# A change to a kernel

A Trainium2 kernel in Tile for eight cores. Each change is traced through the code before it is run; then its result is given, and at the end why.

## The inputs

From the reference program:

~~~python
kernel_name = 'mk_adaln_d1_jaxref_r8_fa9763'
~~~

The reference program's inputs, by name, type and shape, before any split over the cores:

~~~text
L0_attn_x: bfloat16 [1, 2048, 128]
L0_attn_w_qkv: bfloat16 [128, 16, 192]
L0_attn_b_qkv: bfloat16 [16, 192]
L0_attn_w_out: bfloat16 [16, 64, 128]
L0_attn_b_out: bfloat16 [128]
L0_ffn_Wg: bfloat16 [128, 8]
L0_ffn_bg: bfloat16 [8]
L0_ffn_W1: bfloat16 [8, 128, 512]
L0_ffn_b1: bfloat16 [8, 512]
L0_ffn_W2: bfloat16 [8, 512, 128]
L0_ffn_b2: bfloat16 [8, 128]
L0_c: bfloat16 [1, 128]
L0_wmod: bfloat16 [128, 768]
~~~

## The kernel

This version passes the check below. Lines that stand in the diff are not repeated here, as marked.

~~~python
import math
import ml_dtypes
import numpy as np
import concourse.bass as bass
import concourse.tile as tile
from concourse import mybir
F32 = mybir.dt.float32
BF16 = mybir.dt.bfloat16
ALU = mybir.AluOpType
ACTF = mybir.ActivationFunctionType
AX = mybir.AxisListType
PSUM = bass.MemoryType.PSUM
S, D, H, DH = 2048, 128, 16, 64
E, HF = 8, 512
NCH = 4
SCALE = 1.0 / math.sqrt(192.0)
GROUP = [list(range(8))]
def input_shard_spec():
    return {}
def _bf(a):
    return np.asarray(a, dtype=np.float32).astype(ml_dtypes.bfloat16)
def _rope_tables():
    inv = 1.0 / 10000.0 ** (np.arange(0, DH, 2, dtype=np.float32) / DH)
    fr = np.arange(S, dtype=np.float32)[:, None] * inv[None, :]
    cos, sin = np.cos(fr).T, np.sin(fr).T
    c = np.concatenate([cos] * 4, 0)
    s = np.concatenate([-sin, sin] * 2, 0)
    return np.stack([c, s], 0)
def _slope8(h):
    return 8.0 * 2.0 ** (-0.5 * (h + 1))
def _near_table():
    k = np.arange(128, dtype=np.float64)[:, None]
    q = np.arange(128, dtype=np.float64)[None, :]
    out = np.zeros((8, 128, 4, 128))
    for r in range(8):
        for d in range(3):
            a = k - q - 128 * d
            e = np.where(a <= 0, np.exp(_slope8(r) * np.minimum(a, 0.0)), 0.0)
            out[r, :, d, :] = e
        out[r, :, 3, :] = (k <= q)
    return out
def _far_table():
    p = np.arange(128, dtype=np.float64)[:, None]
    m = np.arange(-14, 2, dtype=np.float64)[None, :]
    return np.stack([np.exp(_slope8(8 + r) * (128 * m + p - 128)) for r in range(8)], 0)
def kernel(tc, ins, outs):
    nc = tc.nc
    out = outs[0]
    x = ins["L0_attn_x"][0, :, :]
    wqkv, bqkv = ins["L0_attn_w_qkv"], ins["L0_attn_b_qkv"]
    wout, bout = ins["L0_attn_w_out"], ins["L0_attn_b_out"]
    Wg, bg = ins["L0_ffn_Wg"], ins["L0_ffn_bg"]
    W1, b1, W2, b2 = ins["L0_ffn_W1"], ins["L0_ffn_b1"], ins["L0_ffn_W2"], ins["L0_ffn_b2"]
    cvec, wmod = ins["L0_c"], ins["L0_wmod"]
    rope_d = nc.inline_tensor(_bf(_rope_tables()), name="rope_tab")
    near_d = nc.inline_tensor(_bf(_near_table()), name="near_tab")
    far_d = nc.inline_tensor(_far_table().astype(np.float32), name="far_tab")
    ident_d = nc.inline_tensor(_bf(np.eye(128)), name="ident_tab")
    ET = mybir.EngineType
    with (
        tc.sbuf_pool(name="cst", bufs=1) as cst,
        tc.sbuf_pool(name="wk", bufs=2) as wk,
        tc.sbuf_pool(name="pp", bufs=1) as pp,
        tc.psum_pool(name="ps_s", bufs=2) as ps_s,
# ... lines 65 to 129 stand in the diff
                inc = cc.remote_dma_broadcast_einops(dst[:], src[:], remote_sem=recv, **pattern)
                cc.wait_inc(recv, inc, acquire=[dst[:]])
# ... lines 132 to 151 stand in the diff
            nc.vector.reciprocal(sc[:], sc[:])
            sil = cst.tile([128, 1], BF16, name="sil")
            nc.vector.tensor_tensor(sil[:], sc[:], cT[:], op=ALU.mult)
            pm = ps_w.tile([128, 8], F32, name="pm", tag="w")
            for j, i in enumerate((0, 1, 3, 4)):
                nc.tensor.matmul(
                    pm[:, j : j + 1], wm[:, 128 * i : 128 * i + 128], sil[:], start=True, stop=True
                )
            modc = cst.tile([128, 4], F32, name="modc")
# ... lines 161 to 186 stand in the diff
            nc.vector.tensor_copy(wrot[:, :, :, 32:64], wq4[:, 0:2, :, 0:32])
            wpk = cst.tile([128, 3, 2, 64], BF16, name="wpk")
            nc.vector.tensor_copy(wpk[:], wq4)
            bpk = cst.tile([1, 5, 2, 64], BF16, name="bpk")
            b4 = brow[:].rearrange("a h (s f) -> a s h f", s=3)
            nc.vector.tensor_copy(bpk[:, 0:3, :, :], b4)
            nc.vector.tensor_copy(bpk[:, 3:5, :, 0:32], b4[:, 0:2, :, 32:64])
            nc.vector.tensor_copy(bpk[:, 3:5, :, 32:64], b4[:, 0:2, :, 0:32])
            pbc = ps_w.tile([128, 8], F32, name="pbc", tag="w")
            for s in range(5):
                nc.tensor.matmul(
                    pbc[:, s : s + 1], bpk[:, s, :, :].rearrange("a h f -> a (h f)"), one1[:],
                    start=True, stop=True,
# ... lines 200 to 248 stand in the diff
                    nc.tensor.matmul(
                        pv[:, t, :, :].rearrange("p h f -> p (h f)"), h[:, 128 * t : 128 * t + 128],
# ... lines 251 to 257 stand in the diff
                    vt = pp.tile([128, nkt, 65], BF16, name=f"vs{c2}", tag=f"vs{hh}", bufs=2)
                    for cc in range((nkt + 3) // 4):
                        n = min(4, nkt - 4 * cc)
                        o = 14 - 2 * c2 + 4 * cc
                        nc.gpsimd.tensor_tensor(
                            vt[:, 4 * cc : 4 * cc + n, :], va[cc][:, 0:n, 1, :],
                            far[:, o : o + n].unsqueeze(2).broadcast_to([128, n, 65]), op=ALU.mult,
                        )
                    vs[c2] = vt
                yield
            class Chunk:
                pass
            chunks = []
            def make_chunk(c):
                ck = Chunk()
                ck.c = c
                Q0 = 4 * c
                units = []
                for kt in range(max(0, Q0 - 2), Q0 + 4):
                    for qt in range(max(kt, Q0), min(kt + 2, Q0 + 3) + 1):
                        units.append((0, kt, qt))
                for kt in range(Q0 + 4):
                    for qt in range(max(kt, Q0), Q0 + 4):
                        units.append((1, kt, qt))
                ck.groups = [units[i : i + 8] for i in range(0, len(units), 8)]
                ck.left = {}
                for u in units:
                    key = (u[0], u[2])
                    ck.left[key] = ck.left.get(key, 0) + 1
                ck.av = None
                ck.first = [True, True]
                return ck
            def runs(group, bank):
                res, i = [], 0
                while i < len(group):
                    h, kt, qt = group[i]
                    n = 1
                    while (
                        i + n < len(group)
                        and group[i + n] == (h, kt, qt + n)
                        and not (bank and (i + n) % 4 == 0)
                    ):
                        n += 1
                    res.append((i, h, kt, qt, n))
                    i += n
                return res
            def scores(ck, group):
                c = ck.c
                sp = ps_s.tile([128, 8, 128], F32, name="sp", tag="sp")
                for o, h, kt, qt, n in runs(group, True):
                    qq = qt - 4 * c
                    nc.tensor.matmul(
                        sp[:, o : o + n, :].rearrange("p a b -> p (a b)"),
                        kz[h][kt // 4][:, 128 * (kt % 4) : 128 * (kt % 4) + 128],
                        qT[c][:, 128 * qq : 128 * (qq + n)],
                        start=True, stop=True,
                    )
                n = len(group)
                pt = pp.tile([128, 8, 128], BF16, name="P", tag="P", bufs=6)
                nc.scalar.activation(pt[:, 0:n, :], sp[:, 0:n, :], ACTF.Exp, scale=SCALE)
                return pt
            def masks(ck, group, pt):
                for o, h, kt, qt, n in runs(group, False):
                    if h == 0:
                        d0 = qt - kt
                        nc.vector.tensor_tensor(
                            pt[:, o : o + n, :], pt[:, o : o + n, :], near[:, d0 : d0 + n, :],
                            op=ALU.mult,
                        )
                    elif kt == qt:
                        nc.vector.tensor_tensor(
                            pt[:, o, :], pt[:, o, :], near[:, 3, :], op=ALU.mult
                        )
            def values(ck, group, pt):
                c = ck.c
                if ck.av is None:
                    ck.av = [
                        ps_av.tile([128, 2, 2, 65], F32, name=f"av{hh}", tag=f"av{hh}")
                        for hh in range(2)
                    ]
                for o, (h, kt, qt) in enumerate(group):
                    hh, j = (qt - 4 * c) // 2, qt % 2
                    ck.left[(h, qt)] -= 1
                    rhs = va[kt // 4][:, kt % 4, 0, :] if h == 0 else vs[qt // 2][:, kt, :]
                    nc.tensor.matmul(
                        ck.av[hh][:, j, h, :], pt[:, o, :], rhs,
# ... lines 344 to 349 stand in the diff
                for hh in range(2):
                    rc = wk.tile([128, 2, 2], F32, name="rc", tag="rc")
                    nc.vector.reciprocal(rc[:], ck.av[hh][:, :, :, 64])
                    on = wk.tile([128, 2, 2, 64], BF16, name="on", tag="on")
                    nc.vector.tensor_tensor(
                        on[:], ck.av[hh][:, :, :, 0:64],
                        rc[:].unsqueeze(3).broadcast_to([128, 2, 2, 64]), op=ALU.mult,
                    )
                    for j in range(2):
                        nc.tensor.transpose(
                            pt2[:, 2 * hh + j, :], on[:, j, :, :].rearrange("p h f -> p (h f)"), ident[:]
                        )
                nc.vector.tensor_scalar(
                    a2a_in[c // 2][:, 4 * (c % 2) : 4 * (c % 2) + 4, :], pt2[:], bcol[:, 2:3], None,
                    op0=ALU.add,
# ... lines 365 to 370 stand in the diff
                nc.gpsimd.tensor_tensor(
                    wos[:], wo[:], gate[:, 0:1, :].broadcast_to([128, 8, 128]), op=ALU.mult
                )
                xb = cst.tile([128, 2, 128], F32, name="xb")
                gb0 = cst.tile([128, 128], F32, name="gb0")
                nc.gpsimd.tensor_tensor(gb0[:], bo_bc[:], gate[:, 0, :], op=ALU.mult)
                nc.gpsimd.tensor_tensor(
                    xb[:], xo[:], gb0[:].unsqueeze(1).broadcast_to([128, 2, 128]), op=ALU.add
                )
                b1f = cst.tile([128, E, 4], F32, name="b1f")
                nc.gpsimd.tensor_copy(b1f[:], b1c[:])
                nb1 = cst.tile([128, E, 4], F32, name="nb1")
                nc.gpsimd.tensor_scalar(nb1[:], b1c[:], -1.0, None, op0=ALU.mult)
                b1z = cst.tile([128, ND, 4, 8], BF16, name="b1z")
                nc.gpsimd.memset(b1z[:], 0.0)
                for e in range(ND):
                    nc.gpsimd.tensor_copy(b1z[:, e, :, e], b1c[:, e, :])
                late.update(wos=wos, xb=xb, b1f=b1f, nb1=nb1, b1z=b1z)
            ND = 5
            def const_rows():
                pc_ = ps_w.tile([8, 128], F32, name="pc_", tag="w")
                for i in range(4 * ND):
                    e, k = divmod(i, 4)
                    nc.tensor.matmul(
                        pc_[:], late["b1z"][:, e, k, :], w2[e // 4][:, e % 4, k, :],
                        start=i == 0, stop=i == 4 * ND - 1,
                    )
                yield
                cr = cst.tile([8, 128], BF16, name="cr")
                nc.vector.tensor_tensor(cr[:], pc_[:], b2t[:], op=ALU.add)
                late["cr"] = cr
                yield
            def ffn(pc):
                po = ps_w.tile([128, 128], F32, name="po", tag="w")
                for r in range(8):
                    nc.tensor.matmul(
                        po[:], a2a_out[pc][:, r, :], late["wos"][:, r, :], start=r == 0, stop=r == 7
                    )
                yield
                x1 = wk.tile([128, 128], F32, name="x1", tag="x1")
                nc.vector.tensor_tensor(x1[:], po[:], late["xb"][:, pc, :], op=ALU.add)
                st2 = wk.tile([128, 6], F32, name="st2", tag="st2")
                mv2 = wk.tile([128, 2], F32, name="mv2", tag="mv2")
                nc.vector.bn_stats(st2[:], x1[:])
                nc.vector.bn_aggr(mv2[:], st2[:])
                yield
                rs2 = wk.tile([128, 1], F32, name="rs2", tag="rs2")
                ln_rstd(rs2[:], mv2[:, 1:2])
                yield
                xh2 = wk.tile([128, 128], BF16, name="xh2", tag="xh2")
                nc.vector.tensor_scalar(
                    xh2[:], x1[:], mv2[:, 0:1], rs2[:, 0:1], op0=ALU.subtract, op1=ALU.mult
                )
                pt = ps_w.tile([128, 128], BF16, name="pt3", tag="w")
                nc.tensor.transpose(pt[:], xh2[:], ident[:])
                yield
                h2 = wk.tile([128, 128], BF16, name="h2", tag="h2")
                nc.vector.tensor_scalar(
# ... lines 429 to 443 stand in the diff
                            late["nb1"][:, e, :].unsqueeze(2).broadcast_to([128, 4, 128]), op=ALU.max,
                        )
                    else:
                        for k in range(4):
# ... lines 448 to 516 stand in the diff
                        try:
                            next(fillers[0])
# ... lines 519 to 548 stand in the diff
~~~

## The check

Each version is built for the chip and then run in the instruction-level simulator with its race detector on. The run must end, and the outputs must be finite and agree with the reference within bounds. A version can fail by a data race, a semaphore race, a deadlock, NaN or inf, wrong values, a read of memory that it has not written, or a refusal by the build. The simulator fills memory that was never written with NaN and refuses most reads of bytes that still belong to an earlier tile. Tile gives a tile its slot at its first write; tiles of one tag take their slots in the order in which the code first writes them, while other ready work may be reordered; a deadlock over slots is found when the kernel is built.

## Change 1, to the kernel above

~~~diff
--- before.py
+++ after.py
@@ -65,65 +65,82 @@
         tc.psum_pool(name="ps_av", bufs=1) as ps_av,
         tc.psum_pool(name="ps_w", bufs=2) as ps_w,
     ):
-        nc.scalar.preload_act_table_set("natural_log_exp_and_others")
-        pid = nc.sync.partition_id()
         cT = cst.tile([128, 1], BF16, name="cT")
         wm = cst.tile([128, 768], BF16, name="wm")
         ident = cst.tile([128, 128], BF16, name="ident")
+        x0 = cst.tile([128, 4, 128], BF16, name="x0")
         xo = cst.tile([128, 2, 128], BF16, name="xo")
         wq = cst.tile([128, 2, 192], BF16, name="wq")
         brow = cst.tile([1, 2, 192], BF16, name="brow")
         rope = [cst.tile([128, 2, 512], BF16, name=f"rope{c}") for c in range(NCH)]
         near = cst.tile([128, 4, 128], BF16, name="near")
         far = cst.tile([128, 16], F32, name="far")
+        wo = cst.tile([128, 8, 128], BF16, name="wo")
+        bo_bc = cst.tile([128, 128], BF16, name="bo_bc")
+        b1c = cst.tile([128, E, 4], BF16, name="b1c")
+        b2t = cst.tile([8, 128], BF16, name="b2t")
+        wg = cst.tile([128, 8], BF16, name="wg")
+        bg_bc = cst.tile([128, 8], BF16, name="bg_bc")
+        w1 = [cst.tile([128, 4, HF], BF16, name=f"w1_{i}") for i in range(2)]
+        w2 = [cst.tile([128, 4, 4, 128], BF16, name=f"w2_{i}") for i in range(2)]
         def load_rope(c):
-            nc.sync.dma_start(
+            return nc.sync.dma_start(
                 out=rope[c][:], in_=rope_d[:, :, 512 * c : 512 * (c + 1)].rearrange("s p t -> p s t")
             )
-        nc.scalar.dma_start(out=cT[:], in_=cvec[0:1, :].rearrange("a d -> d a"))
-        nc.scalar.dma_start(out=wm[:], in_=wmod[:, :])
-        nc.scalar.dma_start(out=ident[:], in_=ident_d[:, :])
-        for pc in range(2):
-            nc.sync.dma_start(out=xo[:, pc, :], in_=x[bass.ds(pid * 128 + 1024 * pc, 128), :])
-        wsplit = wqkv.rearrange("d (a r) f -> r d a f", a=2)
-        nc.sync.dma_start(
-            out=wq[:], in_=wsplit[bass.ds(pid, 1), :, :, :].rearrange("r d a f -> (r d) a f")
-        )
-        bsplit = bqkv.rearrange("(a r) f -> r a f", a=2)
-        nc.sync.dma_start(out=brow[:], in_=bsplit[bass.ds(pid, 1), :, :])
-        load_rope(0)
-        nc.sync.dma_start(
-            out=near[:], in_=near_d[bass.ds(pid, 1), :, :, :].rearrange("a p d q -> p (a d) q")
-        )
-        nc.sync.dma_start(out=far[:], in_=far_d[bass.ds(pid, 1), :, :].rearrange("a p m -> p (a m)"))
-        for c in range(1, NCH):
-            load_rope(c)
-        wo = cst.tile([128, 8, 128], BF16, name="wo")
-        nc.sync.dma_start(out=wo[0:64, :, :], in_=wout[0:8, :, :].rearrange("r d m -> d r m"))
-        nc.sync.dma_start(out=wo[64:128, :, :], in_=wout[8:16, :, :].rearrange("r d m -> d r m"))
-        bo_bc = cst.tile([128, 128], BF16, name="bo_bc")
-        nc.sync.dma_start(out=bo_bc[:], in_=bout[:].partition_broadcast(128))
-        b1c = cst.tile([128, E, 4], BF16, name="b1c")
-        nc.sync.dma_start(out=b1c[:], in_=b1[:, :].rearrange("e (p c) -> p e c", c=4))
-        b2t = cst.tile([8, 128], BF16, name="b2t")
-        nc.sync.dma_start(out=b2t[:], in_=b2[:, :])
-        wg = cst.tile([128, 8], BF16, name="wg")
-        nc.sync.dma_start(out=wg[:], in_=Wg[:, :])
-        bg_bc = cst.tile([128, 8], BF16, name="bg_bc")
-        nc.sync.dma_start(out=bg_bc[:], in_=bg[:].partition_broadcast(128))
-        w1 = [cst.tile([128, 4, HF], BF16, name=f"w1_{i}") for i in range(2)]
-        w2 = [cst.tile([128, 4, 4, 128], BF16, name=f"w2_{i}") for i in range(2)]
-        for i in range(2):
-            nc.sync.dma_start(out=w1[i][:], in_=W1[4 * i : 4 * i + 4, :, :].rearrange("e d h -> d e h"))
+        def loads():
+            nc.scalar.dma_start(out=x0[:], in_=x[0:512, :].rearrange("(p t) d -> p t d", t=4))
+            nc.scalar.dma_start(out=cT[:], in_=cvec[0:1, :].rearrange("a d -> d a"))
+            nc.scalar.dma_start(out=wm[:], in_=wmod[:, :])
+            nc.scalar.preload_act_table_set("natural_log_exp_and_others")
+            nc.sync.dma_start(out=ident[:], in_=ident_d[:, :])
+            pid = nc.sync.partition_id()
+            for pc in range(2):
+                nc.sync.dma_start(out=xo[:, pc, :], in_=x[bass.ds(pid * 128 + 1024 * pc, 128), :])
+            wsplit = wqkv.rearrange("d (a r) f -> r d a f", a=2)
             nc.sync.dma_start(
-                out=w2[i][:], in_=W2[4 * i : 4 * i + 4, :, :].rearrange("e (p c) d -> p e c d", c=4)
+                out=wq[:], in_=wsplit[bass.ds(pid, 1), :, :, :].rearrange("r d a f -> (r d) a f")
             )
+            bsplit = bqkv.rearrange("(a r) f -> r a f", a=2)
+            nc.sync.dma_start(out=brow[:], in_=bsplit[bass.ds(pid, 1), :, :])
+            load_rope(0)
+            nc.sync.dma_start(
+                out=near[:], in_=near_d[bass.ds(pid, 1), :, :, :].rearrange("a p d q -> p (a d) q")
+            )
+            nc.sync.dma_start(
+                out=far[:], in_=far_d[bass.ds(pid, 1), :, :].rearrange("a p m -> p (a m)")
+            )
+        def late_loads(after):
+            def behind(d):
+                tc.add_manual_dep(
+                    d.ins, after.ins.name,
+                    mybir.DependencyInfo(mybir.DependencyClass.Sync, mybir.DependencyReason.DATA),
+                    reason="bulk loads follow the gather",
+                )
+            for c in range(1, NCH):
+                d = load_rope(c)
+                if c == 3:
+                    behind(d)
+            behind(nc.sync.dma_start(out=wo[0:64, :, :], in_=wout[0:8, :, :].rearrange("r d m -> d r m")))
+            nc.sync.dma_start(out=wo[64:128, :, :], in_=wout[8:16, :, :].rearrange("r d m -> d r m"))
+            nc.sync.dma_start(out=bo_bc[:], in_=bout[:].partition_broadcast(128))
+            nc.sync.dma_start(out=b1c[:], in_=b1[:, :].rearrange("e (p c) -> p e c", c=4))
+            nc.sync.dma_start(out=b2t[:], in_=b2[:, :])
+            nc.sync.dma_start(out=wg[:], in_=Wg[:, :])
+            nc.sync.dma_start(out=bg_bc[:], in_=bg[:].partition_broadcast(128))
+            for i in range(2):
+                behind(nc.sync.dma_start(
+                    out=w1[i][:], in_=W1[4 * i : 4 * i + 4, :, :].rearrange("e d h -> d e h")
+                ))
+                behind(nc.sync.dma_start(
+                    out=w2[i][:], in_=W2[4 * i : 4 * i + 4, :, :].rearrange("e (p c) d -> p e c d", c=4)
+                ))
         a2a_in = [cst.tile([128, 8, 128], BF16, name=f"a2a_in{i}") for i in range(2)]
         a2a_out = [cst.tile([128, 8, 128], BF16, name=f"a2a_out{i}") for i in range(2)]
         fin_in = [cst.tile([128, 128], BF16, name=f"fin_in{i}") for i in range(2)]
         fin_out = [cst.tile([128, 8, 128], BF16, name=f"fin_out{i}") for i in range(2)]
-        h_in = [cst.tile([128, 128], BF16, name=f"h_in{i}") for i in range(2)]
-        hT = [cst.tile([128, 8, 128], BF16, name=f"hT{i}") for i in range(2)]
+        h_in = cst.tile([128, 2, 128], BF16, name="h_in")
+        hT0 = cst.tile([128, 512], BF16, name="hT0")
+        hT = cst.tile([128, 2, 8, 128], BF16, name="hT")
         def spread(dst, src, pattern):
             with tc.collective(replica_groups=GROUP, shared_outs=[dst[:]], sems=1) as cc:
                 (recv,) = cc.sems
@@ -132,20 +149,23 @@
         GATHER = dict(repeat="R p f -> S p R f")
         SWAP = dict(rearrange="R p S f -> S p R f")
         eps = cst.tile([128, 1], F32, name="eps")
-        nc.gpsimd.memset(eps[:], 1e-5)
         one1 = cst.tile([1, 1], BF16, name="one1")
-        nc.gpsimd.memset(one1[:], 1.0)
         kz = [[cst.tile([128, 512], BF16, name=f"kz{h}_{c}") for c in range(NCH)] for h in range(2)]
         qT = [cst.tile([128, 512], BF16, name=f"qT{c}") for c in range(NCH)]
         va = [cst.tile([128, 4, 2, 65], BF16, name=f"va{c}") for c in range(NCH)]
-        for c in range(NCH):
-            nc.gpsimd.memset(kz[0][c][64:128, :], 0.0)
-            nc.gpsimd.memset(kz[1][c][0:64, :], 0.0)
-            nc.gpsimd.memset(va[c][:, :, :, 64:65], 1.0)
+        def clears():
+            nc.gpsimd.memset(eps[:], 1e-5)
+            nc.gpsimd.memset(one1[:], 1.0)
+            for c in range(NCH):
+                nc.gpsimd.memset(kz[0][c][64:128, :], 0.0)
+                nc.gpsimd.memset(kz[1][c][0:64, :], 0.0)
+                nc.gpsimd.memset(va[c][:, :, :, 64:65], 1.0)
         def ln_rstd(rs, var):
             nc.scalar.activation(rs, var, ACTF.Ln, bias=eps[:, 0:1])
             nc.scalar.activation(rs, rs, ACTF.Exp, scale=-0.5)
-        with tc.manual_schedule(engines={ET.PE, ET.Activation, ET.DVE}):
+        with tc.manual_schedule(engines={ET.PE, ET.Activation, ET.DVE, ET.SP, ET.Pool}):
+            loads()
+            clears()
             sc = cst.tile([128, 1], F32, name="sc")
             nc.scalar.activation(sc[:], cT[:], ACTF.Exp, scale=-1.0)
             nc.vector.tensor_scalar(sc[:], sc[:], 1.0, None, op0=ALU.add)
@@ -161,26 +181,45 @@
             nc.vector.tensor_copy(modc[:], pm[:, 0:4])
             m1 = modc[:].rearrange("p (a b) -> p a b", b=2)[:, :, 1]
             nc.vector.tensor_scalar(m1, m1, 1.0, None, op0=ALU.add)
-            st = cst.tile([128, 2, 6], F32, name="st")
-            mv = cst.tile([128, 2, 2], F32, name="mv")
-            rs = cst.tile([128, 2], F32, name="rs")
-            for t in range(2):
-                nc.vector.bn_stats(st[:, t, :], xo[:, t, :])
-                nc.vector.bn_aggr(mv[:, t, :], st[:, t, :])
-            ln_rstd(rs[:], mv[:, :, 1])
-            xh = cst.tile([128, 2, 128], BF16, name="xh")
-            for t in range(2):
+            wide = ps_s.tile([128, 8, 128], F32, name="wide", tag="sp")
+            def spin(n, cols=128):
+                for _ in range(n):
+                    nc.tensor.matmul(
+                        wide[:, 0, :][:, 0:cols], ident[:], ident[:, 0:cols], start=True, stop=True
+                    )
+            def norm(src, n, dst):
+                st = cst.tile([128, n, 6], F32, name=f"st{n}")
+                mv = cst.tile([128, n, 2], F32, name=f"mv{n}")
+                rs = cst.tile([128, n], F32, name=f"rs{n}")
+                xh = cst.tile([128, n, 128], BF16, name=f"xh{n}")
+                for t in range(n):
+                    nc.vector.bn_stats(st[:, t, :], src[:, t, :])
+                for t in range(n):
+                    nc.vector.bn_aggr(mv[:, t, :], st[:, t, :])
+                ln_rstd(rs[:], mv[:, :, 1])
+                yield
+                pt = ps_w.tile([128, n, 128], BF16, name=f"pt{n}", tag="w")
+                for t in range(n):
+                    nc.vector.tensor_scalar(
+                        xh[:, t, :], src[:, t, :], mv[:, t, 0:1], rs[:, t : t + 1],
+                        op0=ALU.subtract, op1=ALU.mult,
+                    )
+                    nc.tensor.transpose(pt[:, t, :], xh[:, t, :], ident[:])
+                yield
                 nc.vector.tensor_scalar(
-                    xh[:, t, :], xo[:, t, :], mv[:, t, 0:1], rs[:, t : t + 1],
-                    op0=ALU.subtract, op1=ALU.mult,
-                )
-                pt = ps_w.tile([128, 128], BF16, name="pt", tag="w")
-                nc.tensor.transpose(pt[:], xh[:, t, :], ident[:])
-                nc.vector.tensor_scalar(
-                    h_in[t][:], pt[:], modc[:, 1:2], modc[:, 0:1], op0=ALU.mult, op1=ALU.add
-                )
-            for t in range(2):
-                spread(hT[t], h_in[t], GATHER)
+                    dst, pt[:], modc[:, 1:2], modc[:, 0:1], op0=ALU.mult, op1=ALU.add
+                )
+                yield
+            spin(28)
+            n4 = norm(x0, 4, hT0[:].rearrange("d (p t) -> d t p", t=4))
+            n2 = norm(xo, 2, h_in[:])
+            next(n4)
+            next(n2)
+            next(n4)
+            next(n2)
+            next(n4)
+            next(n2)
+            spread(hT, h_in, dict(repeat="R p c f -> S p c R f"))
             wrot = cst.tile([128, 2, 2, 64], BF16, name="wrot")
             wq4 = wq[:].rearrange("d h (s f) -> d s h f", s=3)
             nc.vector.tensor_copy(wrot[:, :, :, 0:32], wq4[:, 0:2, :, 32:64])
@@ -200,49 +239,60 @@
                 )
             bcol = cst.tile([128, 5], F32, name="bcol")
             nc.vector.tensor_copy(bcol[:], pbc[:, 0:5])
-            sil_bc = cst.tile([128, 128], BF16, name="sil_bc")
-            nc.vector.tensor_copy(sil_bc[:], sil[:].broadcast_to([128, 128]))
-            pg = ps_w.tile([128, 2, 128], F32, name="pg", tag="w")
-            nc.tensor.matmul(pg[:, 0, :], sil_bc[:], wm[:, 256:384], start=True, stop=True)
-            nc.tensor.matmul(pg[:, 1, :], sil_bc[:], wm[:, 640:768], start=True, stop=True)
             gate = cst.tile([128, 2, 128], F32, name="gate")
-            gsg = cst.tile([128, 2, 128], F32, name="gsg")
-            nc.vector.tensor_scalar(gsg[:], pg[:], 0.0, 2.0, op0=ALU.is_ge, op1=ALU.mult)
-            nc.vector.tensor_scalar(gsg[:], gsg[:], -1.0, None, op0=ALU.add)
-            nc.vector.tensor_tensor(gate[:], pg[:], gsg[:], op=ALU.mult)
-            nc.vector.scalar_tensor_tensor(
-                gate[:], gate[:], 0.25, gsg[:], op0=ALU.max, op1=ALU.mult
-            )
+            def gates():
+                sil_bc = cst.tile([128, 128], BF16, name="sil_bc")
+                nc.vector.tensor_copy(sil_bc[:], sil[:].broadcast_to([128, 128]))
+                pg = ps_w.tile([128, 2, 128], F32, name="pg", tag="w")
+                nc.tensor.matmul(pg[:, 0, :], sil_bc[:], wm[:, 256:384], start=True, stop=True)
+                nc.tensor.matmul(pg[:, 1, :], sil_bc[:], wm[:, 640:768], start=True, stop=True)
+                gsg = cst.tile([128, 2, 128], F32, name="gsg")
+                nc.vector.tensor_scalar(gsg[:], pg[:], 0.0, 2.0, op0=ALU.is_ge, op1=ALU.mult)
+                nc.vector.tensor_scalar(gsg[:], gsg[:], -1.0, None, op0=ALU.add)
+                nc.vector.tensor_tensor(gate[:], pg[:], gsg[:], op=ALU.mult)
+                nc.vector.scalar_tensor_tensor(
+                    gate[:], gate[:], 0.25, gsg[:], op0=ALU.max, op1=ALU.mult
+                )
             vs = {}
             def prep(c):
-                h = hT[c // 2][:, 4 * (c % 2) : 4 * (c % 2) + 4, :].rearrange("p a b -> p (a b)")
+                h = (
+                    hT0[:] if c == 0 else
+                    hT[:, c // 2, 4 * (c % 2) : 4 * (c % 2) + 4, :].rearrange("p a b -> p (a b)")
+                )
+                by_act = c < 2
                 for s in (1, 0):
-                    p0 = ps_w.tile([128, 512], F32, name="p0", tag="w")
-                    nc.tensor.matmul(
-                        p0[:], wpk[:, s, :, :].rearrange("d h f -> d (h f)"), h, start=True, stop=True
-                    )
-                    p1 = ps_w.tile([128, 512], F32, name="p1", tag="w")
-                    nc.tensor.matmul(
-                        p1[:], wrot[:, s, :, :].rearrange("d h f -> d (h f)"), h, start=True, stop=True
-                    )
+                    ps = []
+                    for w in (wpk[:, s, :, :], wrot[:, s, :, :]):
+                        p = ps_w.tile([128, 512], F32, name="p", tag="w")
+                        nc.tensor.matmul(
+                            p[:], w.rearrange("d h f -> d (h f)"), h, start=True, stop=True
+                        )
+                        ps.append(p)
                     yield
-                    t0 = wk.tile([128, 512], BF16, name="t0", tag="t0")
-                    nc.vector.scalar_tensor_tensor(
-                        t0[:], p0[:], bcol[:, s : s + 1], rope[c][:, 0, :], op0=ALU.add, op1=ALU.mult
-                    )
-                    t1 = wk.tile([128, 512], BF16, name="t1", tag="t1")
-                    nc.vector.scalar_tensor_tensor(
-                        t1[:], p1[:], bcol[:, 3 + s : 4 + s], rope[c][:, 1, :],
-                        op0=ALU.add, op1=ALU.mult,
-                    )
-                    eng = nc.vector if c == 0 else nc.gpsimd
+                    ts = []
+                    for i in range(2):
+                        bias = bcol[:, 3 * i + s : 3 * i + s + 1]
+                        t = wk.tile([128, 512], BF16, name=f"t{i}", tag=f"t{i}")
+                        if by_act:
+                            nc.scalar.activation(t[:], ps[i][:], ACTF.Identity, bias=bias)
+                            nc.vector.tensor_tensor(t[:], t[:], rope[c][:, i, :], op=ALU.mult)
+                        else:
+                            nc.vector.scalar_tensor_tensor(
+                                t[:], ps[i][:], bias, rope[c][:, i, :], op0=ALU.add, op1=ALU.mult
+                            )
+                        ts.append(t)
+                    t0, t1 = ts
                     if s == 1:
-                        eng.tensor_tensor(kz[0][c][0:64, :], t0[0:64, :], t1[0:64, :], op=ALU.add)
-                        eng.tensor_tensor(
+                        last = nc.vector.tensor_tensor(
+                            kz[0][c][0:64, :], t0[0:64, :], t1[0:64, :], op=ALU.add
+                        )
+                        nc.vector.tensor_tensor(
                             kz[1][c][64:128, :], t0[64:128, :], t1[64:128, :], op=ALU.add
                         )
+                        if c == 1:
+                            late_loads(last)
                     else:
-                        eng.tensor_tensor(qT[c][:], t0[:], t1[:], op=ALU.add)
+                        nc.vector.tensor_tensor(qT[c][:], t0[:], t1[:], op=ALU.add)
                     yield
                 pv = ps_w.tile([128, 4, 2, 64], F32, name="pv", tag="w")
                 for t in range(4):
@@ -251,7 +301,10 @@
                         wpk[:, 2, :, :].rearrange("d h f -> d (h f)"), start=True, stop=True,
                     )
                 yield
-                nc.vector.tensor_copy(va[c][:, :, :, 0:64], pv[:])
+                if by_act:
+                    nc.scalar.copy(va[c][:, :, :, 0:64], pv[:])
+                else:
+                    nc.vector.tensor_copy(va[c][:, :, :, 0:64], pv[:])
                 for hh in range(2):
                     c2 = 2 * c + hh
                     nkt = 2 * c2 + 2
@@ -344,6 +397,12 @@
                         start=ck.first[hh], stop=ck.left[(h, qt)] == 0, skip_group_check=True,
                     )
                     ck.first[hh] = False
+            def deliver(pc):
+                spread(fin_out[pc], fin_in[pc], GATHER)
+                nc.sync.dma_start(
+                    out=out[0, 1024 * pc : 1024 * (pc + 1), :].rearrange("(r p) d -> p r d", p=128),
+                    in_=fin_out[pc][:],
+                )
             def finish(ck):
                 c = ck.c
                 pt2 = ps_w.tile([128, 4, 128], BF16, name="pt2", tag="w")
@@ -365,6 +424,8 @@
                 )
                 if c % 2 == 1:
                     spread(a2a_out[c // 2], a2a_in[c // 2], SWAP)
+                if c == 3:
+                    deliver(0)
             late = {}
             def late_setup():
                 wos = cst.tile([128, 8, 128], BF16, name="wos")
@@ -429,15 +490,25 @@
                     h2[:], pt[:], modc[:, 3:4], modc[:, 2:3], op0=ALU.mult, op1=ALU.add
                 )
                 yield
-                def up(e):
-                    ph = ps_s.tile([128, 4, 128], F32, name="ph", tag="sp")
+                pgt = ps_w.tile([128, 8], F32, name="pgt", tag="w")
+                nc.tensor.matmul(pgt[:], h2[:], wg[:], start=True, stop=True)
+                hds = {}
+                phs = {}
+                def up(i):
+                    e = order[i]
+                    if i % 2 == 0:
+                        phs[0] = ps_s.tile([128, 8, 128], F32, name="ph", tag="sp")
+                    ph = phs[0][:, 4 * (i % 2) : 4 * (i % 2) + 4, :]
                     for k in range(4):
                         nc.tensor.matmul(
                             ph[:, k, :],
                             w1[e // 4][:, e % 4, :].rearrange("d (p c) -> d c p", c=4)[:, k, :],
                             h2[:], start=True, stop=True,
                         )
-                    hd = wk.tile([128, 4, 128], BF16, name="hd", tag="hd", bufs=4)
+                    return ph
+                def evac(i, ph):
+                    e = order[i]
+                    hd = wk.tile([128, 4, 128], BF16, name="hd", tag="hd", bufs=5)
                     if e < ND:
                         nc.vector.tensor_tensor(
                             hd[:], ph[:],
@@ -448,69 +519,68 @@
                             nc.scalar.activation(
                                 hd[:, k, :], ph[:, k, :], ACTF.Relu, bias=late["b1f"][:, e, k : k + 1]
                             )
-                    return hd
-                order = [0, 5, 1, 6, 2, 7, 3, 4]
-                hds = [up(order[0])]
-                pgt = ps_w.tile([128, 8], F32, name="pgt", tag="w")
-                nc.tensor.matmul(pgt[:], h2[:], wg[:], start=True, stop=True)
-                hds.append(up(order[1]))
-                yield
+                    hds[i] = hd
+                acc = wk.tile([128, 128], F32, name="acc", tag="acc")
+                def down(i):
+                    e = order[i]
+                    pe_ = ps_w.tile([128, 128], F32, name="pe_", tag="w")
+                    for k in range(4):
+                        nc.tensor.matmul(
+                            pe_[:], hds[i][:, k, :], w2[e // 4][:, e % 4, k, :],
+                            start=k == 0, stop=k == 3,
+                        )
+                    return pe_
+                def gather(i, pe_):
+                    e = order[i]
+                    if i == 0:
+                        nc.vector.tensor_scalar(acc[:], pe_[:], gw[:, e : e + 1], None, op0=ALU.mult)
+                    else:
+                        nc.vector.scalar_tensor_tensor(
+                            acc[:], pe_[:], gw[:, e : e + 1], acc[:], op0=ALU.mult, op1=ALU.add
+                        )
+                order = [0, 5, 1, 6, 2, 3, 7, 4]
+                p = [up(0), up(1)]
                 gt = wk.tile([128, 8], F32, name="gt", tag="gt")
                 nc.vector.tensor_tensor(gt[:], pgt[:], bg_bc[:], op=ALU.add)
                 nc.scalar.activation(gt[:], gt[:], ACTF.Exp, scale=-1.0)
-                yield
+                evac(0, p[0])
+                evac(1, p[1])
+                yield
+                p += [up(2), up(3)]
                 nc.vector.tensor_scalar(gt[:], gt[:], 1.0, None, op0=ALU.add)
                 nc.vector.reciprocal(gt[:], gt[:])
                 gw = wk.tile([128, 8], F32, name="gw", tag="gw")
                 nc.vector.scalar_tensor_tensor(gw[:], gt[:], 0.5, gt[:], op0=ALU.is_gt, op1=ALU.mult)
                 gwb = wk.tile([128, 8], BF16, name="gwb", tag="gwb")
                 nc.vector.tensor_copy(gwb[:], gw[:])
-                acc = wk.tile([128, 128], F32, name="acc", tag="acc")
-                pend = None
-                for i in range(8):
-                    e = order[i]
-                    if i == 0:
-                        pgw = ps_w.tile([8, 128], BF16, name="pgw", tag="w")
-                        nc.tensor.transpose(pgw[:], gwb[:], ident[:])
-                        gwT = wk.tile([8, 128], BF16, name="gwT", tag="gwT")
-                        nc.vector.tensor_copy(gwT[:], pgw[:])
-                    pe_ = ps_w.tile([128, 128], F32, name="pe_", tag="w")
-                    for k in range(4):
-                        nc.tensor.matmul(
-                            pe_[:], hds[i][:, k, :], w2[e // 4][:, e % 4, k, :],
-                            start=k == 0, stop=k == 3,
-                        )
-                    if i + 2 < 8:
-                        hds.append(up(order[i + 2]))
-                    if i == 0:
-                        nc.vector.scalar_tensor_tensor(
-                            acc[:], pe_[:], gw[:, e : e + 1], x1[:], op0=ALU.mult, op1=ALU.bypass
-                        ) if False else nc.vector.tensor_scalar(
-                            acc[:], pe_[:], gw[:, e : e + 1], None, op0=ALU.mult
-                        )
-                        pb = ps_w.tile([128, 128], F32, name="pb", tag="w")
-                        nc.tensor.matmul(pb[:], gwT[:], late["cr"][:], start=True, stop=True)
-                        nc.vector.tensor_tensor(acc[:], acc[:], pb[:], op=ALU.add)
-                    else:
-                        nc.vector.scalar_tensor_tensor(
-                            acc[:], pe_[:], gw[:, e : e + 1], acc[:], op0=ALU.mult, op1=ALU.add
-                        )
-                    yield
+                evac(2, p[2])
+                evac(3, p[3])
+                yield
+                d = down(0)
+                pgw = ps_w.tile([8, 128], BF16, name="pgw", tag="w")
+                nc.tensor.transpose(pgw[:], gwb[:], ident[:])
+                gwT = wk.tile([8, 128], BF16, name="gwT", tag="gwT")
+                gather(0, d)
+                nc.vector.tensor_copy(gwT[:], pgw[:])
+                yield
+                for i in range(1, 8):
+                    d = down(i)
+                    if i + 3 < 8:
+                        p.append(up(i + 3))
+                        evac(i + 3, p[i + 3])
+                    gather(i, d)
+                    if i % 2:
+                        yield
+                pb = ps_w.tile([128, 128], F32, name="pb", tag="w")
+                nc.tensor.matmul(pb[:], gwT[:], late["cr"][:], start=True, stop=True)
+                nc.vector.tensor_tensor(acc[:], acc[:], pb[:], op=ALU.add)
                 nc.vector.tensor_tensor(acc[:], acc[:], gate[:, 1, :], op=ALU.mult)
                 nc.vector.tensor_tensor(fin_in[pc][:], acc[:], x1[:], op=ALU.add)
                 yield
-                spread(fin_out[pc], fin_in[pc], GATHER)
-                nc.sync.dma_start(
-                    out=out[0, 1024 * pc : 1024 * (pc + 1), :].rearrange("(r p) d -> p r d", p=128),
-                    in_=fin_out[pc][:],
-                )
-                yield
             for _ in prep(0):
                 pass
-            late_setup()
             fillers = [prep(1)]
-            pend = []
-            done = set()
+            to_mask, pend = [], []
             def advance(n):
                 for _ in range(n):
                     while fillers:
@@ -519,30 +589,41 @@
                             break
                         except StopIteration:
                             fillers.pop(0)
-            def drain(keep):
+            def drain(keep_mask, keep):
+                while len(to_mask) > keep_mask:
+                    item = to_mask.pop(0)
+                    masks(*item[:3])
+                    pend.append(item)
                 while len(pend) > keep:
                     ck, group, pt, last = pend.pop(0)
                     values(ck, group, pt)
                     if last:
                         finish(ck)
+            def setup():
+                gates()
+                yield
+                late_setup()
+                yield
             rate = {0: 3, 1: 2, 2: 2, 3: 2}
             for c in range(NCH):
                 ck = make_chunk(c)
                 for gi, group in enumerate(ck.groups):
                     pt = scores(ck, group)
-                    drain(1)
-                    masks(ck, group, pt)
-                    pend.append((ck, group, pt, gi == len(ck.groups) - 1))
+                    drain(0, 1)
+                    to_mask.append((ck, group, pt, gi == len(ck.groups) - 1))
                     advance(rate[c])
                 if c + 1 < NCH:
                     advance(100)
                     if c + 2 < NCH:
                         fillers.append(prep(c + 2))
+                if c == 0:
+                    fillers.append(setup())
                 if c == 1:
                     fillers.append(const_rows())
                 if c == 2:
                     fillers.append(ffn(0))
-            drain(0)
+            drain(0, 0)
             advance(100)
             for _ in ffn(1):
                 pass
+            deliver(1)
~~~

### Trace

1. The hunks in order.
 - Head: the `cst` tiles are declared first, with a new `x0`. Loads are wrapped in `loads()` (scalar: x0, cT, wm; sync: ident, xo, wq, brow, `load_rope(0)`, near, far) and in `late_loads(after)` (rope 1..3, wo, bo_bc, b1c, b2t, wg, bg_bc, w1, w2).
 - `h_in` becomes [128,2,128], `hT` [128,2,8,128], and `hT0` [128,512] is new.
 - The memsets go into `clears()`. SP and Pool join `manual_schedule`.
 - `wide` (tag "sp"), `spin`, a `norm` generator (tag "w"), and one gather in place of two.
 - `gates()` is deferred. `prep` reads `hT0` for c=0, uses ScalarE for c<2, and calls `late_loads(last)` at c=1.
 - `deliver(pc)` is called in `finish` for c=3 and at the end.
 - `ffn` is reworked: `up` packs two experts per "sp" tile, plus `evac`, `down`, `gather`.
 - The driver has `to_mask`, `drain(keep_mask, keep)`, and `setup()` as a filler.

2. First-use order of the clears and loads. `clears()` is traced before `ln_rstd` reads `eps` and before `one1` is used. `ident`, `cT` and `wm` are loaded in `loads()`, the first call inside the schedule. Each write is traced ahead of its reads.

3. `x0` and `hT0`. `x[0:512, :].rearrange("(p t) d -> p t d", t=4)` puts token 4p+t at partition p, slot t. After the transpose `pt[d, t, p]` is token 4p+t. The destination `hT0[:].rearrange("d (p t) -> d t p", t=4)` writes it to column 4p+t. So column n is token n, and 0..511 is the set that `hT` held for chunk 0. Shapes are [128,4,128] on both sides.

4. Slots of tag "w" (two) through `norm`. `pm` takes slot 0 and is last read by the `modc` copy. pt4 takes slot 1, and pt2 takes slot 0 once `pm` is released. The third `next(n4)` reads pt4 and the third `next(n2)` reads pt2. `pbc` follows after those reads. No cycle.

5. PSUM banks. `ps_s` has two tiles of 8·128·4 = 4096 bytes, which is 4 banks. av0 and av1 take one bank each (260·4 = 1040 bytes). `ps_w` takes two. The total is 8 of 8, as the Trainium skill's page "PSUM — Partial Sum Buffer" gives 8 banks of 2 KiB. `wide` shares tag "sp" and adds none.

6. The gather. The source is p c f on rank R, and the pattern "R p c f -> S p c R f" gives p c R f, which is `hT`'s layout. Chunk c≥1 reads `hT[:, c // 2, 4 * (c % 2) : ...]`, so chunk 1 takes ranks 4..7 of half 0, tokens 512..1023.

7. Who writes `rope[c]` before `prep(c)` reads it? Previously `for c in range(1, NCH): load_rope(c)` ran at the head. That block is removed. `loads()` now holds only `load_rope(0)`. The other calls are in `late_loads`: `for c in range(1, NCH): d = load_rope(c)`. The only call of `late_loads` is `if c == 1: late_loads(last)` inside `prep`.

8. `prep` by hand.
 - c=0: `for _ in prep(0): pass` runs to its end, reading `rope[0]`, which `loads()` wrote. The test `c == 1` is false, so nothing late is loaded.
 - c=1: `fillers = [prep(1)]`, stepped by `advance(3)` after the first group of chunk 0. The first `next` emits two matmuls into "p" tiles. The second `next` does i=0: `nc.scalar.activation(t[:], ps[0][:], ACTF.Identity, bias=bias)`, then `nc.vector.tensor_tensor(t[:], t[:], rope[c][:, i, :], op=ALU.mult)`, a read of `rope[1][:, 0, :]`. Then i=1 reads `rope[1][:, 1, :]`. Then `last = nc.vector.tensor_tensor(kz[0][c][0:64, :], ...)`, the second kz add, and only then `late_loads(last)`, which traces `load_rope(1)`.
 So both multiplies by `rope[1]` are traced before any instruction that writes `rope[1]`.

9. Could the load still land first, since it is on another queue and carries no `behind` edge (only c == 3 does)? Dependencies follow traced order: the multiply comes first and the DMA second, so the relation is a write after a read, and the DMA waits for the multiply. A late write never becomes the source of an earlier read. Nothing else writes `rope[1]`: its tile is its own in `cst` (name `rope1`, bufs=1). Since a tile gets its slot at its first write, at this read `rope[1]` has neither a slot nor data. The suspicion stands.

10. `rope[2]` and `rope[3]`. `prep(2)` is appended after `advance(100)` at c=0, by which time `prep(1)` has called `late_loads`. Those reads follow their writes, as do wo, b1c, b2t, w1 and w2: `setup()` runs in chunk 1, `const_rows()` in chunk 2, `ffn(0)` in chunk 3. Only `rope[1]` is reversed.

11. `deliver(0)` at the end of chunk 3: is `fin_in[0]` written by then? Chunk 3 has 12 units for h=0 and 52+3+2+1 = 58 for h=1, total 70, so 9 groups and 18 advances. `ffn(0)` yields 5 times up to `h2`, then twice, once after `down(0)`, four times in the loop (i = 1, 3, 5, 7) and once at the end: 13, exhausted on the 14th step. `finish` of chunk 3 runs in `drain(0, 0)` after all 18. The write precedes the read.

12. Can `finish`'s `pt2` meet two "p" tiles held across a yield? `finish` of chunk c runs at the second group of chunk c+1, after one `advance(2)`. Two steps of `prep` end after the second yield, with both p tiles read. In chunk 3 two steps of `ffn(0)` end after `po` is read. No cycle over tag "w".

13. `ffn` experts. `hds[i]` is filled for 0..3 before `down(0)`, and `evac(i + 3)` in trip i=1 fills 4, in trip 4 fills 7. Tile hd 4 takes the fifth buffer; hd 5, in trip 2, reuses hd 0's, read by `down(0)`. `up(i)` for odd i uses the second half of `phs[0]`, set by the even i before it. Holds.

14. Weighing. The reversed `rope[1]` is certain on every schedule, because it is in traced order and comes early, in the first chunk. If the bytes were merely passed through they would be the NaN fill and would reach `kz[.][1]`; but what is met first is the read itself, of a tile nobody has yet written. The forecast is a read of unwritten memory at the multiply by `rope[1]` in `prep(1)`.

Verdict before the run: it reads memory that it has not written, or goes out of bounds (chance of passing: 4 in 100).

### Result

The version read memory that it had not written, or went out of bounds.

~~~text
concourse.bass_interp.WorkerFailure: Worker process crashed during simulation: 1 (exit code 1), 2 (exit code 1), 3 (exit code 1), 4 (exit code 1), 5 (exit code 1), 7 (exit code 1), 8 (exit code 1)
Worker 1 raised RuntimeError: Attempt to read data for sbuf tensor rope1_120 (id: 14) accessed memory that's uninitialized
(The other workers' errors are in this exception's `raised`, and on stderr.)
~~~

## Trying a fix

Steps 7 and 8 found this fault. `rope1_120` in the message of worker 1 is `rope[1]`, read by the multiply in `prep(1)` before `late_loads(last)` traces its load. The repair must trace that load before `prep(1)`; in `loads()` it also keeps the bulk loads behind the chunk 1 add.

~~~diff
--- before.py
+++ after.py
@@ -110,4 +110,5 @@
                 out=far[:], in_=far_d[bass.ds(pid, 1), :, :].rearrange("a p m -> p (a m)")
             )
+            load_rope(1)
         def late_loads(after):
             def behind(d):
@@ -117,5 +118,5 @@
                     reason="bulk loads follow the gather",
                 )
-            for c in range(1, NCH):
+            for c in range(2, NCH):
                 d = load_rope(c)
                 if c == 3:
~~~

`rope[1]` is now written in `loads()`, so both multiplies in `prep(1)` depend on that DMA. `rope[2]` and `rope[3]` are still loaded before `prep(2)` and `prep(3)` are traced. No tile is added, and the load waits for no compute, so no new cycle arises. What remains is a fault that the early stop hid, in the gather, in the manual edges or in the reworked `ffn`; the hand counts of slots and steps speak against one. Chance of passing: 86 in 100.

The patched version passed the check.

The pass confirms the cause and the patch: with `load_rope(1)` in `loads()` no second fault shows in the simulator (the patched version was not run on a chip). The patch cures the fault and gives up only rope 1's late load. "Must trace that load before `prep(1)`" is too strict: ahead of its first multiply by `rope[1]` is enough, so a load traced inside `prep(1)` but before that multiply would also do.

## Why change 1 failed

Tile derives dependencies from traced order (from the code and Tile's rules), so a load traced after a read comes as a write after a read and cannot feed it. The passing kernel was protected by `for c in range(1, NCH):` with `load_rope(c)` at its head.

A chip would be harmed too (not run): both chunk 1 key tiles would be rotated with whatever bytes lay there. The `s == 0` reads are traced after the load.

The trace in hindsight. Steps 7 and 8 decided it. Step 8 calls `last` "the second kz add", but `last = nc.vector.tensor_tensor(kz[0][c][0:64, :], ...)` is the first of the two; the order against the multiplies is unaffected. Step 9 correctly made the late load a write after a read, but its words "has neither a slot nor data" go too far: the message names an SBUF tensor, so the read was built with an address and only the data was missing.

The counts hold on recounting: 12 + 58 = 70 units, 9 groups, 18 advances, 13 yields in `ffn`, 8 PSUM banks. The crash came during simulation, so the build had ended without a deadlock over slots, which bears out steps 4 and 12. The failing run stopped at the read of `rope[1]` and did not test steps 10 and 11, nor step 13 beyond its slots. The patched version leaves the lines of those steps unchanged, apart from where rope 1 is loaded, and its pass supports them in the simulator only.

To carry over. When a change moves a load, follow the calls and generator steps in the order in which they run, and check that the load is traced before the first read that needs it, including reads in the very trip that issues the load.
